# A change to a kernel

A Trainium2 kernel in Tile for eight cores. Each change is traced through the code before it is run; then its result is given, and at the end why.

## The inputs

From the reference program:

~~~python
kernel_name = 'mk_seq_preln_d1_jaxref_r8_d7b363'
_drawn_inputs = setup_float32
def setup_float32(seed: int=0):
    np.random.seed(seed)
    _w = jnp.asarray
    def _L0_attn_setup():
        import jax, jax.numpy as jnp
        import numpy as np
        NUM_HEADS = 16
        DIM = 128
        key = jax.random.key(0)
        kx, kwq, kbq, kwk, kbk = jax.random.split(key, 5)
        B, N, C = (2, 256, DIM)
        s = 1.0 / np.sqrt(C)
        return {'x': jax.random.normal(kx, (B, N, C), dtype=jnp.float32), 'Wq': jax.random.normal(kwq, (C, C), dtype=jnp.float32) * s, 'bq': jax.random.normal(kbq, (C,), dtype=jnp.float32) * 0.01, 'Wk': jax.random.normal(kwk, (C, C), dtype=jnp.float32) * s, 'bk': jax.random.normal(kbk, (C,), dtype=jnp.float32) * 0.01}
    _L0_attn_in = _L0_attn_setup()
    def _L0_ffn_setup():
        import jax, jax.numpy as jnp
        import numpy as np
        D_MODEL = 128
        N_EXPERTS = 8
        TOP_K = 2
        FFN_HIDDEN = 4 * D_MODEL
        key = jax.random.key(0)
        ks = jax.random.split(key, 6)
        def xavier(k, shape):
            fan_in, fan_out = (shape[-2], shape[-1])
            lim = jnp.sqrt(6.0 / (fan_in + fan_out))
            return jax.random.uniform(k, shape, jnp.float32, -lim, lim)
        x = jax.random.normal(ks[0], (4, 256, D_MODEL), jnp.float32)
        w_gate = xavier(ks[1], (N_EXPERTS, D_MODEL))
        W1 = xavier(ks[2], (N_EXPERTS, D_MODEL, FFN_HIDDEN))
        b1 = jnp.zeros((N_EXPERTS, FFN_HIDDEN), jnp.float32)
        W2 = xavier(ks[3], (N_EXPERTS, FFN_HIDDEN, D_MODEL))
        b2 = jnp.zeros((N_EXPERTS, D_MODEL), jnp.float32)
        return {'x': x, 'w_gate': w_gate, 'W1': W1, 'b1': b1, 'W2': W2, 'b2': b2}
    _L0_ffn_in = _L0_ffn_setup()
    _d = {'L0_attn_x': _L0_attn_in['x'], 'L0_attn_Wq': _L0_attn_in['Wq'], 'L0_attn_bq': _L0_attn_in['bq'], 'L0_attn_Wk': _L0_attn_in['Wk'], 'L0_attn_bk': _L0_attn_in['bk'], 'L0_ffn_w_gate': _L0_ffn_in['w_gate'], 'L0_ffn_W1': _L0_ffn_in['W1'], 'L0_ffn_b1': _L0_ffn_in['b1'], 'L0_ffn_W2': _L0_ffn_in['W2'], 'L0_ffn_b2': _L0_ffn_in['b2']}
    _x0 = _d['L0_attn_x']
    _d['L0_attn_x'] = jax.random.normal(jax.random.fold_in(jax.random.key(0), 1), (4, 512, 128), dtype=_x0.dtype)
    del _x0
    return _d
def setup_float32(seed=0):
    import zlib
    import numpy as np
    out = dict(_drawn_inputs(seed))
    spreads = {'L0_ffn_b1': (0.0, 0.1), 'L0_ffn_b2': (0.0, 0.1)}
    factors = {'L0_attn_bq': 37.686, 'L0_attn_bk': 3.684}
    for name, (base, spread) in spreads.items():
        noise = np.random.default_rng([zlib.crc32(name.encode()), seed]).standard_normal(out[name].shape)
        drawn = base * np.exp(spread * noise) if base else spread * noise
        out[name] = jnp.asarray(drawn.astype(out[name].dtype))
    for name, factor in factors.items():
        out[name] = (out[name] * factor).astype(out[name].dtype)
    return out
def setup_inputs():
    return {k: jnp.asarray(v).astype(jnp.bfloat16) for k, v in setup_float32(0).items()}
~~~

## The kernel

This version passes the check below.

~~~python
import numpy as np
import ml_dtypes
from concourse import mybir, bass
AF = mybir.ActivationFunctionType
ALU = mybir.AluOpType
AX = mybir.AxisListType
ET = mybir.EngineType
BF = mybir.dt.bfloat16
F32 = mybir.dt.float32
SCALE = 128.0 ** -0.5
EPS = 1e-5
def input_shard_spec():
    return {"L0_attn_x": (("core_a", "core_b"), None, None)}
def kernel(tc, ins, outs):
    nc = tc.nc
    out = outs[0]
    with (
        tc.sbuf_pool(name="cst", bufs=1) as cst,
        tc.sbuf_pool(name="wk", bufs=2) as wk,
        tc.sbuf_pool(name="wkp", bufs=3) as wkp,
        tc.psum_pool(name="ps_s", bufs=2) as ps_s,
        tc.psum_pool(name="ps_a", bufs=2) as ps_a,
        tc.psum_pool(name="ps_m", bufs=2) as ps_m,
    ):
        everyA = cst.tile([128, 8, 128], BF, name="everyA")
        everyB = cst.tile([128, 8, 128], BF, name="everyB")
        mineA = cst.tile([128, 128], BF, name="mineA")
        mineB = cst.tile([128, 128], BF, name="mineB")
        with tc.manual_schedule(engines={ET.PE, ET.Activation, ET.DVE, ET.Pool, ET.SP}):
            dsrc = cst.tile([128, 128], BF, name="dsrc")
            nc.vector.memset(dsrc[:], 1.0)
            ones = dsrc
            epst = cst.tile([128, 1], F32, name="epst")
            nc.vector.memset(epst[:], EPS)
            mhalf = cst.tile([128, 1], F32, name="mhalf")
            nc.vector.memset(mhalf[:], -0.5)
            brow = cst.tile([128, 2, 128], BF, name="brow")
            nc.vector.memset(brow[:], 0.0)
            bqm = cst.tile([128, 544], BF, name="bqm")
            nc.vector.memset(bqm[:], 0.0)
            wqm = cst.tile([128, 544], BF, name="wqm")
            nc.vector.memset(wqm[:], 0.0)
            half = nc.vector.snap(nc.vector.partition_id() % 2)
            x_sb = cst.tile([128, 2, 2, 128], BF, name="x_sb")
            nc.sync.dma_start(out=x_sb[:], in_=ins["L0_attn_x"][0].rearrange("(h p t) d -> p h t d", h=2, t=2))
            wkq = cst.tile([128, 2, 128], BF, name="wkq")
            c_dr = nc.inline_tensor(np.eye(128, dtype=np.float32).astype(ml_dtypes.bfloat16), name="c_ident")
            ident = cst.tile([128, 128], BF, name="ident")
            nc.sync.dma_start(out=ident[:], in_=c_dr[:, :])
            bkr = brow[:, 0, :]
            nc.sync.dma_start(out=brow[0:1, 1, :], in_=ins["L0_attn_bq"][:].unsqueeze(0))
            nc.sync.dma_start(out=brow[0:1, 0, :], in_=ins["L0_attn_bk"][:].unsqueeze(0))
            nc.sync.dma_start(out=wkq[:, 1, :], in_=ins["L0_attn_Wq"][:, :])
            nc.scalar.preload_act_table_set("natural_log_exp_and_others")
            nc.sync.dma_start(out=wkq[:, 0, :], in_=ins["L0_attn_Wk"][:, :])
            wg = cst.tile([8, 128], BF, name="wg")
            nc.sync.dma_start(out=wg[:], in_=ins["L0_ffn_w_gate"][:, :])
            b2t = cst.tile([8, 128], BF, name="b2t")
            nc.sync.dma_start(out=b2t[:], in_=ins["L0_ffn_b2"][:, :])
            b1r = cst.tile([64, 128], BF, name="b1r")
            for r in range(2):
                nc.sync.dma_start(out=b1r[32 * r:32 * r + 32, :], in_=ins["L0_ffn_b1"].rearrange("e (c p) -> (e c) p", c=4))
            w1 = cst.tile([128, 8, 512], BF, name="w1")
            nc.sync.dma_start(out=w1[:], in_=ins["L0_ffn_W1"].rearrange("e d h -> d e h"))
            w2 = cst.tile([128, 8, 4, 128], BF, name="w2")
            nc.sync.dma_start(out=w2[:], in_=ins["L0_ffn_W2"].rearrange("e (c p) d -> p e c d", c=4))
            kT = cst.tile([128, 4, 128], BF, name="kT")
            vaug = cst.tile([128, 4, 16, 10], BF, name="vaug")
            qm = cst.tile([128, 2, 4, 128], BF, name="qm")
            xown = cst.tile([128, 2, 128], BF, name="xown")
            def diag(a):
                return a.rearrange("p (j s) -> p j s", s=136)[:, :, 0:128].rearrange("p j (g c) -> p j g c", c=32)[:, :, :, 0:8]
            nc.gpsimd.memset(vaug[:, :, :, 8:10], 1.0)
            nc.gpsimd.tensor_copy(diag(bqm[0:1, :]), brow[0:1, 1, :].rearrange("p (g j d) -> p j g d", g=4, j=4))
            nc.gpsimd.tensor_copy(diag(wqm[:]), wkq[:, 1, :].rearrange("p (g j d) -> p j g d", g=4, j=4))
            def xs_v(i):
                return x_sb[:, bass.ds(half if i < 2 else 1 - half, 1), i % 2, :].squeeze(1)
            def dummy(o, n, start=False):
                while n > 0:
                    m = min(n, 512)
                    w = o.shape[-1]
                    m = min(m, w)
                    if m > 128:
                        m -= m % 128
                        nc.tensor.matmul(o[:, 0:m], lhsT=dsrc[:], rhs=dsrc[:].unsqueeze(1).to_broadcast([128, m // 128, 128]),
                                         start=start, stop=True, skip_group_check=True)
                    else:
                        nc.tensor.matmul(o[:, 0:m], lhsT=dsrc[:], rhs=dsrc[:, 0:m], start=start, stop=True, skip_group_check=True)
                    n -= m
            def dummy_ct(o, n):
                for cg in range(4):
                    nc.tensor.matmul(o[32 * cg:32 * cg + 32, 0:n], lhsT=dsrc[:, 0:32],
                                     rhs=dsrc[:, 0:64].unsqueeze(1).to_broadcast([128, n // 64, 64]), start=True, stop=True, skip_group_check=True)
            st = cst.tile([128, 4, 6], F32, name="st")
            mv = cst.tile([128, 4, 2], F32, name="mv")
            lg = cst.tile([128, 4], F32, name="lg")
            rs = cst.tile([128, 4], F32, name="rs")
            xn = cst.tile([128, 4, 128], BF, name="xn")
            xnT = cst.tile([128, 4, 128], BF, name="xnT")
            wup = ps_s.tile([128, 1024], F32, name="s")
            dummy(wup[:, 0:512], 3200, True)
            nc.vector.bn_stats(st[:, 0, :], xs_v(0))
            nc.vector.bn_stats(st[:, 1, :], xs_v(1))
            nc.vector.bn_aggr(mv[:, 0, :], st[:, 0, :])
            nc.scalar.activation(lg[:, 0:1], mv[:, 0, 1:2], AF.Ln, bias=epst[:])
            nc.scalar.activation(rs[:, 0:1], lg[:, 0:1], AF.Exp, scale=-0.5)
            nc.vector.bn_stats(st[:, 2, :], xs_v(2))
            nc.vector.bn_stats(st[:, 3, :], xs_v(3))
            for i in range(1, 4):
                nc.vector.bn_aggr(mv[:, i, :], st[:, i, :])
            nc.scalar.activation(lg[:, 1:4], mv[:, 1:4, 1], AF.Ln, bias=epst[:])
            nc.scalar.activation(rs[:, 1:4], lg[:, 1:4], AF.Exp, scale=-0.5)
            def norm(i):
                nc.vector.tensor_scalar(xn[:, i, :], xs_v(i), mv[:, i, 0:1], rs[:, i:i + 1], op0=ALU.subtract, op1=ALU.mult)
            norm(0)
            def q_proj(pq, j, js, t):
                nc.tensor.matmul(pq[:, j, :], lhsT=wqm[:, 128 * js:128 * js + 128], rhs=xnT[:, t, :],
                                 start=False, stop=True, skip_group_check=True)
            def q_bias(pq, j, js):
                nc.tensor.matmul(pq[:, j, :], lhsT=bqm[:, 128 * js:128 * js + 128], rhs=ones[:],
                                 start=(j == 0), stop=False, skip_group_check=True)
            pq = [ps_a.tile([128, 2, 128], F32, name="acc") for _ in range(2)]
            for b in range(2):
                for j in range(2):
                    q_bias(pq[b], j, 2 * b + j)
            pk = ps_m.tile([128, 2, 128], F32, name="m")
            nc.tensor.matmul(pk[:, 0, :], lhsT=bkr, rhs=ones[:], start=True, stop=False, skip_group_check=True)
            dummy(wup[:, 0:512], 128, True)
            pt0 = ps_m.tile([128, 128], BF, name="m")
            nc.tensor.transpose(pt0[:], xn[:, 0, :], ident[:])
            nc.vector.tensor_copy(xnT[:, 0, :], pt0[:])
            dummy(wup[:, 0:512], 384, True)
            nc.tensor.matmul(pk[:, 0, :], lhsT=wkq[:, 0, :], rhs=xnT[:, 0, :], start=False, stop=True, skip_group_check=True)
            for b in range(2):
                for j in range(2):
                    q_proj(pq[b], j, 2 * b + j, 0)
            norm(1)
            nc.scalar.activation(kT[:, 0, :], pk[:, 0, :], AF.Copy)
            nc.vector.tensor_copy(qm[:, 0, 0:2, :], pq[0][:])
            nc.scalar.activation(qm[:, 0, 2:4, :], pq[1][:], AF.Copy)
            def tile_T(i, n):
                pt = ps_m.tile([128, n, 128], BF, name="m")
                for k in range(n):
                    nc.tensor.transpose(pt[:, k, :], xn[:, i + k, :], ident[:])
                nc.vector.tensor_copy(xnT[:, i:i + n, :], pt[:])
            def tile_K(i, n):
                p = ps_m.tile([128, n, 128], F32, name="m")
                pf = p[:].rearrange("p a b -> p (a b)")
                nc.tensor.matmul(p[:], lhsT=bkr, rhs=ones[:].unsqueeze(1).to_broadcast([128, n, 128]), start=True, stop=False, skip_group_check=True)
                nc.tensor.matmul(pf, lhsT=wkq[:, 0, :], rhs=xnT[:, i:i + n, :].rearrange("p a b -> p (a b)"), start=False, stop=True, skip_group_check=True)
                nc.vector.tensor_copy(kT[:, i:i + n, :], p[:])
            def tile_V(i):
                p = ps_m.tile([128, 128], F32, name="m")
                nc.tensor.matmul(p[:], lhsT=ones[:], rhs=bkr, start=True, stop=False, skip_group_check=True)
                nc.tensor.matmul(p[:], lhsT=xnT[:, i, :], rhs=wkq[:, 0, :], start=False, stop=True, skip_group_check=True)
                nc.vector.tensor_copy(vaug[:, i, :, 0:8], p[:].rearrange("p (h d) -> p h d", d=8))
            def q_B(half_):
                p = ps_m.tile([128, 2, 128], F32, name="m")
                for j in range(2):
                    q_bias(p, j, 2 * half_ + j)
                for j in range(2):
                    q_proj(p, j, 2 * half_ + j, 1)
                nc.vector.tensor_copy(qm[:, 1, 2 * half_:2 * half_ + 2, :], p[:])
            tri = cst.tile([128, 8, 8], F32, name="tri")
            en = cst.tile([128, 8], F32, name="en")
            b1T = cst.tile([128, 32], F32, name="b1T")
            wgT = cst.tile([128, 8], BF, name="wgT")
            def late_const():
                nc.gpsimd.memset(tri[:], 0.0)
                for e in range(1, 8):
                    nc.gpsimd.memset(tri[:, e, 0:e], 1.0)
                nc.gpsimd.memset(en[:], float(np.exp(1.0)))
                pt = ps_m.tile([128, 8], BF, name="m")
                nc.tensor.transpose(pt[:], wg[:], ident[0:8, 0:8])
                nc.vector.tensor_copy(wgT[:], pt[:])
            def late_const2():
                pb = ps_m.tile([128, 32], BF, name="m")
                nc.tensor.transpose(pb[:], b1r[0:32, :], ident[0:32, 0:32])
                nc.vector.tensor_copy(b1T[:], pb[:])
                nc.vector.tensor_copy(xown[:, 0, :], xs_v(0))
                nc.vector.tensor_copy(xown[:, 1, :], xs_v(1))
            batches = [(t, kc, gp) for t in range(2) for kc in range(4) for gp in range(2)]
            DUMMY = {0: 256, 1: 256, 2: 256, 5: 448, 6: 448, 7: 192, 8: 192, 9: 448, 10: 448, 11: 384}
            stiles, ptiles, av, avd = {}, {}, {}, {}
            def emit_S(i):
                t, kc, gp = batches[i]
                s = ps_s.tile([128, 2, 4, 128], F32, name="s")
                for g2 in range(2):
                    g = 2 * gp + g2
                    nc.tensor.matmul(s[:, g2, :, :], lhsT=kT[32 * g:32 * g + 32, kc, :], rhs=qm[32 * g:32 * g + 32, t, :, :],
                                     start=True, stop=True, skip_group_check=True)
                stiles[i] = s
            def emit_exp(i):
                s = stiles[i]
                p = wkp.tile([128, 8, 128], BF, name="p")
                nc.scalar.activation(p[:], s[:].rearrange("p a b c -> p (a b) c"), AF.Exp, scale=SCALE)
                ptiles[i] = p
            xy = [None, None]
            def av_init(f):
                xy[f] = ps_a.tile([128, 2, 2, 128], F32, name="acc")
                nc.vector.memset(xy[f][:], 0.0)
            def emit_AV(i):
                t, kc, gp = batches[i]
                p = ptiles[i]
                for hh in range(8):
                    cg, j = hh % 4, hh // 4
                    nc.tensor.matmul(xy[gp][32 * cg:32 * cg + 9, t, j, :], lhsT=vaug[:, kc, 8 * gp + 4 * j + cg, 0:9], rhs=p[:, hh, :],
                                     start=False, stop=(kc == 3), skip_group_check=True)
            R = {}
            avs, avt = {}, {}
            def av_copy(t, f):
                if f == 0:
                    avs[t] = wk.tile([128, 4, 128], BF, name="avs")
                nc.vector.tensor_copy(avs[t][:, 2 * f:2 * f + 2, :], xy[f][:, t])
            def av_T(t, f):
                avt[t, f] = ps_m.tile([128, 2, 128], BF, name="m")
                for j in range(2):
                    nc.tensor.transpose(avt[t, f][:, j, :], avs[t][:, 2 * f + j, :], ident[:])
            def resid(t, f):
                if f == 0:
                    R[t] = {"x2": wk.tile([128, 128], F32, name="x2")}
                src = avt[t, f][:].rearrange("p j (g c) -> p j g c", c=32)
                rc = wk.tile([128, 2, 4], F32, name="rc")
                nc.vector.reciprocal(rc[:], src[:, :, :, 8])
                x2 = R[t]["x2"][:, 64 * f:64 * f + 64]
                nc.vector.tensor_tensor(out=x2.rearrange("p (j g c) -> p j g c", j=2, g=4), in0=src[:, :, :, 0:8],
                                        in1=rc[:].unsqueeze(3).to_broadcast([128, 2, 4, 8]), op=ALU.mult)
                nc.vector.tensor_tensor(out=x2, in0=x2, in1=xown[:, t, 64 * f:64 * f + 64], op=ALU.add)
            def ln2_a(t):
                r = R[t]
                st2 = wk.tile([128, 6], F32, name="st2")
                mv2 = wk.tile([128, 2], F32, name="mv2")
                nc.vector.bn_stats(st2[:], r["x2"][:])
                nc.vector.bn_aggr(mv2[:], st2[:])
                rs2 = wk.tile([128, 1], F32, name="rs2")
                ve2 = wk.tile([128, 1], F32, name="ve2")
                nc.vector.tensor_scalar(ve2[:], mv2[:, 1:2], EPS, None, op0=ALU.add)
                nc.gpsimd.tensor_tensor(out=rs2[:], in0=ve2[:], in1=mhalf[:], op=ALU.pow)
                r["mv"], r["rs"] = mv2, rs2
            def ln2_b(t):
                r = R[t]
                xn2 = wk.tile([128, 128], BF, name="xn2")
                nc.vector.tensor_scalar(xn2[:], r["x2"][:], r["mv"][:, 0:1], r["rs"][:], op0=ALU.subtract, op1=ALU.mult)
                r["xn"] = xn2
            def xT(t):
                r = R[t]
                p = ps_m.tile([128, 128], BF, name="m")
                nc.tensor.transpose(p[:], r["xn"][:], ident[:])
                r["xT"] = wk.tile([128, 128], BF, name="xn2T")
                nc.vector.tensor_copy(r["xT"][:], p[:])
            def gate_lg(t):
                r = R[t]
                lgp = ps_m.tile([128, 8], F32, name="m")
                nc.tensor.matmul(lgp[:], lhsT=r["xT"][:], rhs=wgT[:], start=True, stop=True, skip_group_check=True)
                lg2 = wk.tile([128, 8], F32, name="lg2")
                nc.vector.tensor_copy(lg2[:], lgp[:])
                mx = wk.tile([128, 1], F32, name="mx")
                nc.vector.reduce_max(mx[:], lg2[:], axis=AX.X)
                ls = wk.tile([128, 8], F32, name="ls")
                nc.vector.tensor_scalar(ls[:], lg2[:], mx[:], None, op0=ALU.subtract)
                ex = wk.tile([128, 8], F32, name="ex")
                nc.gpsimd.tensor_tensor(out=ex[:], in0=en[:], in1=ls[:], op=ALU.pow)
                r["lg"], r["ex"] = lg2, ex
            def gate_rank(t):
                r = R[t]
                e = nc.gpsimd if t == 0 else nc.vector
                lj = r["lg"][:].unsqueeze(1).to_broadcast([128, 8, 8])
                le = r["lg"][:].unsqueeze(2).to_broadcast([128, 8, 8])
                gt = wk.tile([128, 8, 8], F32, name="gt")
                nc.vector.tensor_tensor(out=gt[:], in0=lj, in1=le, op=ALU.is_gt)
                eq = wk.tile([128, 8, 8], F32, name="eq")
                nc.vector.tensor_tensor(out=eq[:], in0=lj, in1=le, op=ALU.is_equal)
                e.tensor_tensor(out=eq[:], in0=eq[:], in1=tri[:], op=ALU.mult)
                e.tensor_tensor(out=gt[:], in0=gt[:], in1=eq[:], op=ALU.add)
                r["gt"] = gt
            def gate_w(t):
                r = R[t]
                rk = wk.tile([128, 8], F32, name="rk")
                nc.vector.reduce_sum(rk[:], r["gt"][:], axis=AX.X)
                r["rk"] = rk
                sm = wk.tile([128, 1], F32, name="sm")
                nc.vector.reduce_sum(sm[:], r["ex"][:], axis=AX.X)
                rsm = wk.tile([128, 1], F32, name="rsm")
                nc.vector.reciprocal(rsm[:], sm[:])
                cw = wk.tile([128, 8], F32, name="cw")
                nc.vector.tensor_scalar(cw[:], r["rk"][:], 1.5, rsm[:], op0=ALU.is_lt, op1=ALU.mult)
                nc.vector.tensor_tensor(out=cw[:], in0=cw[:], in1=r["ex"][:], op=ALU.mult)
                cwb = wk.tile([128, 8], BF, name="cwb")
                nc.vector.tensor_copy(cwb[:], cw[:])
                r["cw"], r["cwb"] = cw, cwb
            def gate_b2a(t):
                r = R[t]
                pc = ps_m.tile([8, 128], BF, name="m")
                nc.tensor.transpose(pc[:], r["cwb"][:], ident[:])
                r["cwT"] = wk.tile([8, 128], BF, name="cwT")
                nc.vector.tensor_copy(r["cwT"][:], pc[:])
            def gate_b2b(t):
                r = R[t]
                r["pb"] = ps_m.tile([128, 128], F32, name="m")
                nc.tensor.matmul(r["pb"][:], lhsT=r["cwT"][:], rhs=b2t[:], start=True, stop=True, skip_group_check=True)
            def comb_b2(t):
                nacc = wk.tile([128, 128], F32, name="accs")
                nc.vector.tensor_tensor(out=nacc[:], in0=acc[t], in1=R[t]["pb"][:], op=ALU.add)
                acc[t] = nacc[:]
            def w1_bias(h, e, r):
                nc.tensor.matmul(h, lhsT=b1r[32 * r:32 * r + 32, :],
                                 rhs=ident[32 * r:32 * r + 32, 32 * r + 4 * e:32 * r + 4 * e + 4].unsqueeze(2).to_broadcast([32, 4, 128]),
                                 start=True, stop=False, skip_group_check=True)
            def w1_main(h, e, x2T, first=False):
                for c in range(4):
                    nc.tensor.matmul(h[:, c, :], lhsT=w1[:, e, 128 * c:128 * c + 128], rhs=x2T[:],
                                     start=(first and c == 0), stop=True, skip_group_check=True)
            hA = cst.tile([128, 8, 4, 128], BF, name="hA")
            preh = {}
            def preA(e):
                preA_pe(e)
                preA_dve(e)
            def preA_pe(e):
                h = ps_m.tile([128, 4, 128], F32, name="m")
                w1_main(h, e, R[0]["xT"], True)
                preh[e] = h
            def preA_dve(e):
                h = preh[e]
                nc.vector.tensor_tensor(out=hA[:, e, :, :], in0=h[:], in1=b1T[:, 4 * e:4 * e + 4].unsqueeze(2).to_broadcast([128, 4, 128]), op=ALU.add)
            hB = {}
            def w1_psum(t, q):
                h = ps_s.tile([128, 2, 4, 128], F32, name="s")
                for e2 in range(2):
                    w1_bias(h[:, e2], 2 * q + e2, e2)
                hB[t, q] = h
            def w1_go(t, q):
                for e2 in range(2):
                    w1_main(hB[t, q][:, e2], 2 * q + e2, R[t]["xT"])
            pre = {8: [lambda: av_T(0, 1), lambda: resid(0, 1), lambda: ln2_a(0), lambda: ln2_b(0)]}
            pre[12] = [lambda: gate_lg(0), lambda: gate_rank(0), lambda: preA(0)]
            extras = {
                0: [lambda: tile_V(1)],
                1: [lambda: tile_V(2)],
                2: [lambda: tile_V(3)],
                3: [lambda: q_B(0)],
                4: [lambda: q_B(1)],
                5: [late_const],
                6: [lambda: av_copy(0, 0), late_const2],
                7: [lambda: av_T(0, 0), lambda: av_copy(0, 1), lambda: resid(0, 0)],
                11: [lambda: xT(0)],
                13: [lambda: preA(1)],
                14: [lambda: av_copy(1, 0), lambda: preA(2)],
                15: [lambda: av_copy(1, 1), lambda: av_T(1, 0), lambda: resid(1, 0)],
            }
            tile_T(1, 1)
            dummy(wup[:, 0:512], 1152, True)
            emit_S(0)
            emit_S(1)
            emit_exp(0)
            norm(2)
            norm(3)
            tile_K(1, 1)
            av_init(0)
            tile_T(2, 2)
            tile_K(2, 2)
            tile_V(0)
            av_init(1)
            for i in range(16):
                if i + 1 < 16:
                    emit_exp(i + 1)
                if i + 2 < 16:
                    emit_S(i + 2)
                for f in pre.get(i, []):
                    f()
                emit_AV(i)
                if i in DUMMY:
                    dm = ps_m.tile([128, 512], F32, name="m")
                    dummy_ct(dm[:], DUMMY[i])
                for f in extras.get(i, []):
                    f()
            nc.scalar.preload_act_table(AF.Gelu)
            def w2_main(y, e4, e, ge, first):
                for c in range(4):
                    nc.tensor.matmul(y[:, e4, :], lhsT=ge[:, c, :], rhs=w2[:, e, c, :],
                                     start=(first and c == 0), stop=(c == 3), skip_group_check=True)
            def combine(t, y, e4, e, acc, mine):
                last = (t == 0 and e == 3) or (t == 1 and e == 7)
                nacc = mine[:] if last else wk.tile([128, 128], F32, name="accs")[:]
                nc.vector.scalar_tensor_tensor(out=nacc, in0=y[:, e4, :], scalar=R[t]["cw"][:, e:e + 1], in1=acc,
                                               op0=ALU.mult, op1=ALU.add)
                return nacc
            y = {}
            def gelu(t, q):
                ge = wkp.tile([128, 2, 4, 128], BF, name="ge")
                src = hA[:, 2 * q:2 * q + 2, :, :] if (t == 0 and q < 2) else hB[t, q][:]
                nc.scalar.activation(ge[:], src, AF.Gelu)
                return ge
            def w2_q(t, q, ge):
                new = (t, q // 2) not in y
                if new:
                    y[t, q // 2] = ps_a.tile([128, 4, 128], F32, name="acc")
                for e2 in range(2):
                    w2_main(y[t, q // 2], 2 * (q % 2) + e2, 2 * q + e2, ge[:, e2], new and e2 == 0)
            acc = {}
            def comb(t, q, mine):
                for e2 in range(2):
                    e = 2 * q + e2
                    acc[t] = combine(t, y[t, e // 4], e % 4, e, acc.get(t, R[t]["x2"][:]), mine)
            preA_pe(3)
            w1_psum(0, 2)
            av_T(1, 1)
            resid(1, 1)
            ln2_a(1)
            preA_dve(3)
            ln2_b(1)
            w1_go(0, 2)
            w1_psum(0, 3)
            w1_go(0, 3)
            ge = {}
            for q in (0, 2, 3, 1):
                ge[q] = gelu(0, q)
            w2_q(0, 0, ge[0])
            w2_q(0, 2, ge[2])
            xT(1)
            gate_w(0)
            w1_psum(1, 0)
            w1_go(1, 0)
            gate_lg(1)
            gate_b2a(0)
            comb(0, 0, mineA)
            gate_rank(1)
            comb(0, 2, mineA)
            w1_psum(1, 1)
            w2_q(0, 3, ge[3])
            gate_b2b(0)
            comb_b2(0)
            w1_go(1, 1)
            comb(0, 3, mineA)
            w2_q(0, 1, ge[1])
            comb(0, 1, mineA)
            gate_w(1)
            for q in range(4):
                ge = gelu(1, q)
                if q + 2 < 4:
                    w1_psum(1, q + 2)
                    w1_go(1, q + 2)
                if q == 1:
                    gate_b2a(1)
                w2_q(1, q, ge)
                if q == 1:
                    gate_b2b(1)
                    comb(1, 0, mineB)
                    comb(1, 1, mineB)
                    comb_b2(1)
                elif q:
                    comb(1, q, mineB)
        ov = out.rearrange("b (h p t) d -> p (b h) t d", h=2, t=2)
        for t, (mn, ev) in enumerate(((mineA, everyA), (mineB, everyB))):
            with tc.collective(replica_groups=[list(range(8))], shared_outs=[ev[:]], sems=1) as cc:
                (recv,) = cc.sems
                cc.remote_dma_broadcast_einops(ev[:], mn[:], remote_sem=recv, repeat="R p f -> S p R f")
                cc.wait_inc(recv, 16, acquire=[ev[:]])
            nc.sync.dma_start(out=ov[:, :, t, :], in_=ev[:])
~~~

## The check

Each version is built for the chip and then run in the instruction-level simulator with its race detector on. The run must end, and the outputs must be finite and agree with the reference within bounds. A version can fail by a data race, a semaphore race, a deadlock, NaN or inf, wrong values, a read of memory that it has not written, or a refusal by the build. The simulator fills memory that was never written with NaN and refuses most reads of bytes that still belong to an earlier tile. Tile gives a tile its slot at its first write; tiles of one tag take their slots in the order in which the code first writes them, while other ready work may be reordered; a deadlock over slots is found when the kernel is built. The race detector takes semaphore waits and drains, with what follows from them, as order. Queue order serves between TensorE's matmuls and transposes, except in the row-tile case below; on another engine it does not order a compute instruction's write after an earlier compute instruction's read, whatever the distance. It also counts as data races, when nothing orders them, two engines on one PSUM bank and 32-partition quadrant, reads included; two matmuls from different row tiles of one tiling mode into one bank and quadrant; and two Pool instructions in which different Q7 cores both read or both write the same 16 partitions, the cores being counted from each operand's start partition. A wait on an engine's compute instruction covers its earlier compute instructions. Most reads of SBUF or PSUM bytes last written under another tensor's name are refused, padding included.

## Change 1, to the kernel above

~~~diff
--- before.py
+++ after.py
@@ -17,7 +17,7 @@
     with (
         tc.sbuf_pool(name="cst", bufs=1) as cst,
         tc.sbuf_pool(name="wk", bufs=2) as wk,
-        tc.sbuf_pool(name="wkp", bufs=3) as wkp,
+        tc.sbuf_pool(name="wkp", bufs=4) as wkp,
         tc.psum_pool(name="ps_s", bufs=2) as ps_s,
         tc.psum_pool(name="ps_a", bufs=2) as ps_a,
         tc.psum_pool(name="ps_m", bufs=2) as ps_m,
@@ -213,19 +213,19 @@
                     avs[t] = wk.tile([128, 4, 128], BF, name="avs")
                 nc.vector.tensor_copy(avs[t][:, 2 * f:2 * f + 2, :], xy[f][:, t])
             def av_T(t, f):
-                avt[t, f] = ps_m.tile([128, 2, 128], BF, name="m")
+                if f == 0:
+                    avt[t] = ps_m.tile([128, 4, 128], BF, name="m")
                 for j in range(2):
-                    nc.tensor.transpose(avt[t, f][:, j, :], avs[t][:, 2 * f + j, :], ident[:])
-            def resid(t, f):
-                if f == 0:
-                    R[t] = {"x2": wk.tile([128, 128], F32, name="x2")}
-                src = avt[t, f][:].rearrange("p j (g c) -> p j g c", c=32)
-                rc = wk.tile([128, 2, 4], F32, name="rc")
+                    nc.tensor.transpose(avt[t][:, 2 * f + j, :], avs[t][:, 2 * f + j, :], ident[:])
+            def resid(t):
+                x2t = wk.tile([128, 128], F32, name="x2")
+                R[t] = {"x2": x2t}
+                src = avt[t][:].rearrange("p j (g c) -> p j g c", c=32)
+                rc = wk.tile([128, 4, 4], F32, name="rc")
                 nc.vector.reciprocal(rc[:], src[:, :, :, 8])
-                x2 = R[t]["x2"][:, 64 * f:64 * f + 64]
-                nc.vector.tensor_tensor(out=x2.rearrange("p (j g c) -> p j g c", j=2, g=4), in0=src[:, :, :, 0:8],
-                                        in1=rc[:].unsqueeze(3).to_broadcast([128, 2, 4, 8]), op=ALU.mult)
-                nc.vector.tensor_tensor(out=x2, in0=x2, in1=xown[:, t, 64 * f:64 * f + 64], op=ALU.add)
+                nc.vector.tensor_tensor(out=x2t[:].rearrange("p (j g c) -> p j g c", j=4, g=4), in0=src[:, :, :, 0:8],
+                                        in1=rc[:].unsqueeze(3).to_broadcast([128, 4, 4, 8]), op=ALU.mult)
+                nc.vector.tensor_tensor(out=x2t[:], in0=x2t[:], in1=xown[:, t, :], op=ALU.add)
             def ln2_a(t):
                 r = R[t]
                 st2 = wk.tile([128, 6], F32, name="st2")
@@ -299,9 +299,9 @@
                 r["pb"] = ps_m.tile([128, 128], F32, name="m")
                 nc.tensor.matmul(r["pb"][:], lhsT=r["cwT"][:], rhs=b2t[:], start=True, stop=True, skip_group_check=True)
             def comb_b2(t):
-                nacc = wk.tile([128, 128], F32, name="accs")
-                nc.vector.tensor_tensor(out=nacc[:], in0=acc[t], in1=R[t]["pb"][:], op=ALU.add)
-                acc[t] = nacc[:]
+                nacc = wk.tile([128, 128], F32, name="accs0")
+                nc.vector.tensor_tensor(out=nacc[:], in0=acc[t][0], in1=R[t]["pb"][:], op=ALU.add)
+                acc[t][0] = nacc[:]
             def w1_bias(h, e, r):
                 nc.tensor.matmul(h, lhsT=b1r[32 * r:32 * r + 32, :],
                                  rhs=ident[32 * r:32 * r + 32, 32 * r + 4 * e:32 * r + 4 * e + 4].unsqueeze(2).to_broadcast([32, 4, 128]),
@@ -331,22 +331,9 @@
             def w1_go(t, q):
                 for e2 in range(2):
                     w1_main(hB[t, q][:, e2], 2 * q + e2, R[t]["xT"])
-            pre = {8: [lambda: av_T(0, 1), lambda: resid(0, 1), lambda: ln2_a(0), lambda: ln2_b(0)]}
-            pre[12] = [lambda: gate_lg(0), lambda: gate_rank(0), lambda: preA(0)]
-            extras = {
-                0: [lambda: tile_V(1)],
-                1: [lambda: tile_V(2)],
-                2: [lambda: tile_V(3)],
-                3: [lambda: q_B(0)],
-                4: [lambda: q_B(1)],
-                5: [late_const],
-                6: [lambda: av_copy(0, 0), late_const2],
-                7: [lambda: av_T(0, 0), lambda: av_copy(0, 1), lambda: resid(0, 0)],
-                11: [lambda: xT(0)],
-                13: [lambda: preA(1)],
-                14: [lambda: av_copy(1, 0), lambda: preA(2)],
-                15: [lambda: av_copy(1, 1), lambda: av_T(1, 0), lambda: resid(1, 0)],
-            }
+            def D(n):
+                dm = ps_m.tile([128, 512], F32, name="m")
+                dummy_ct(dm[:], n)
             tile_T(1, 1)
             dummy(wup[:, 0:512], 1152, True)
             emit_S(0)
@@ -354,101 +341,136 @@
             emit_exp(0)
             norm(2)
             norm(3)
+            av_init(0)
             tile_K(1, 1)
-            av_init(0)
             tile_T(2, 2)
+            av_init(1)
             tile_K(2, 2)
-            tile_V(0)
-            av_init(1)
-            for i in range(16):
-                if i + 1 < 16:
-                    emit_exp(i + 1)
-                if i + 2 < 16:
-                    emit_S(i + 2)
-                for f in pre.get(i, []):
+            steps = {
+                2: [lambda: tile_V(0)],
+                3: [lambda: emit_AV(0), lambda: D(192), lambda: tile_V(1)],
+                4: [lambda: emit_AV(1), lambda: D(192), lambda: tile_V(2)],
+                5: [lambda: emit_AV(2), lambda: D(192), lambda: tile_V(3)],
+                6: [lambda: emit_AV(3), lambda: q_B(0)],
+                7: [lambda: emit_AV(4), lambda: q_B(1)],
+                8: [lambda: emit_AV(5), lambda: emit_AV(6), lambda: D(192), lambda: av_copy(0, 0)],
+                9: [lambda: emit_AV(7), lambda: D(384), late_const, lambda: av_copy(0, 1)],
+                10: [lambda: av_T(0, 0), lambda: av_T(0, 1), lambda: resid(0), lambda: ln2_a(0), lambda: emit_AV(8), lambda: D(192)],
+                11: [lambda: emit_AV(9), lambda: D(448), late_const2],
+                12: [lambda: ln2_b(0), lambda: emit_AV(10), lambda: D(448)],
+                13: [lambda: emit_AV(11), lambda: D(320), lambda: xT(0)],
+                14: [lambda: gate_lg(0), lambda: gate_rank(0), lambda: preA(0), lambda: emit_AV(12)],
+                15: [lambda: emit_AV(13), lambda: preA(1)],
+            }
+            for i in range(2, 16):
+                emit_exp(i - 1)
+                emit_S(i)
+                for f in steps[i]:
                     f()
-                emit_AV(i)
-                if i in DUMMY:
-                    dm = ps_m.tile([128, 512], F32, name="m")
-                    dummy_ct(dm[:], DUMMY[i])
-                for f in extras.get(i, []):
-                    f()
+            emit_exp(15)
+            emit_AV(14)
+            av_copy(1, 0)
+            w1_psum(0, 2)
+            emit_AV(15)
+            av_copy(1, 1)
+            w1_go(0, 2)
+            av_T(1, 0)
+            av_T(1, 1)
+            resid(1)
+            ln2_a(1)
+            gate_w(0)
+            ln2_b(1)
             nc.scalar.preload_act_table(AF.Gelu)
-            def w2_main(y, e4, e, ge, first):
-                for c in range(4):
-                    nc.tensor.matmul(y[:, e4, :], lhsT=ge[:, c, :], rhs=w2[:, e, c, :],
-                                     start=(first and c == 0), stop=(c == 3), skip_group_check=True)
-            def combine(t, y, e4, e, acc, mine):
-                last = (t == 0 and e == 3) or (t == 1 and e == 7)
-                nacc = mine[:] if last else wk.tile([128, 128], F32, name="accs")[:]
-                nc.vector.scalar_tensor_tensor(out=nacc, in0=y[:, e4, :], scalar=R[t]["cw"][:, e:e + 1], in1=acc,
-                                               op0=ALU.mult, op1=ALU.add)
-                return nacc
-            y = {}
+            y, acc, gel, cnt = {}, {}, {}, [0]
+            def gelu_later(t, q):
+                return lambda: gelu(t, q)
             def gelu(t, q):
-                ge = wkp.tile([128, 2, 4, 128], BF, name="ge")
-                src = hA[:, 2 * q:2 * q + 2, :, :] if (t == 0 and q < 2) else hB[t, q][:]
-                nc.scalar.activation(ge[:], src, AF.Gelu)
-                return ge
-            def w2_q(t, q, ge):
-                new = (t, q // 2) not in y
-                if new:
-                    y[t, q // 2] = ps_a.tile([128, 4, 128], F32, name="acc")
+                g = wkp.tile([128, 2, 4, 128], BF, name="ge")
+                src = hA[:, 2 * q:2 * q + 2, :, :] if (t == 0 and q == 0) else hB[t, q][:]
+                nc.scalar.activation(g[:], src, AF.Gelu)
+                gel[t, q] = g
+            def w2_q(t, q):
+                g = gel[t, q]
+                pool, nm = ((ps_a, "acc"), (ps_a, "acc"), (ps_m, "m"))[cnt[0] % 3]
+                cnt[0] += 1
+                y[t, q] = pool.tile([128, 2, 128], F32, name=nm)
                 for e2 in range(2):
-                    w2_main(y[t, q // 2], 2 * (q % 2) + e2, 2 * q + e2, ge[:, e2], new and e2 == 0)
-            acc = {}
-            def comb(t, q, mine):
-                for e2 in range(2):
-                    e = 2 * q + e2
-                    acc[t] = combine(t, y[t, e // 4], e % 4, e, acc.get(t, R[t]["x2"][:]), mine)
-            preA_pe(3)
-            w1_psum(0, 2)
-            av_T(1, 1)
-            resid(1, 1)
-            ln2_a(1)
-            preA_dve(3)
-            ln2_b(1)
-            w1_go(0, 2)
+                    for c in range(4):
+                        nc.tensor.matmul(y[t, q][:, e2, :], lhsT=g[:, e2, c, :], rhs=w2[:, 2 * q + e2, c, :],
+                                         start=(e2 == 0 and c == 0), stop=(c == 3), skip_group_check=True)
+            def stt(t, q, e2, in1, dst):
+                sc = R[t]["cw"][:, 2 * q + e2:2 * q + e2 + 1]
+                if in1 is None:
+                    nc.vector.tensor_scalar(dst, y[t, q][:, e2, :], sc, None, op0=ALU.mult)
+                else:
+                    nc.vector.scalar_tensor_tensor(out=dst, in0=y[t, q][:, e2, :], scalar=sc, in1=in1, op0=ALU.mult, op1=ALU.add)
+            def comb(t, q, mine=None):
+                a = acc.setdefault(t, [R[t]["x2"][:], None])
+                if mine is None:
+                    for e2 in range(2):
+                        n = wk.tile([128, 128], F32, name="accs%d" % e2)
+                        stt(t, q, e2, a[e2], n[:])
+                        a[e2] = n[:]
+                else:
+                    n = wk.tile([128, 128], F32, name="accs0")
+                    stt(t, q, 0, a[0], n[:])
+                    stt(t, q, 1, n[:], mine[:])
+            def merge(t):
+                a = acc[t]
+                n = wk.tile([128, 128], F32, name="accs0")
+                nc.vector.tensor_tensor(out=n[:], in0=a[0], in1=a[1], op=ALU.add)
+                a[0], a[1] = n[:], None
             w1_psum(0, 3)
             w1_go(0, 3)
             ge = {}
             for q in (0, 2, 3, 1):
-                ge[q] = gelu(0, q)
-            w2_q(0, 0, ge[0])
-            w2_q(0, 2, ge[2])
+                ge[q] = gelu_later(0, q)
+            ge[0]()
+            ge[2]()
+            w2_q(0, 0)
+            w1_psum(0, 1)
+            w1_go(0, 1)
+            ge[3]()
+            ge[1]()
             xT(1)
-            gate_w(0)
             w1_psum(1, 0)
+            gate_lg(1)
             w1_go(1, 0)
-            gate_lg(1)
+            gate_rank(1)
+            gelu(1, 0)
+            comb(0, 0)
+            w1_psum(1, 1)
+            w1_go(1, 1)
+            gelu(1, 1)
+            w2_q(0, 2)
+            comb(0, 2)
             gate_b2a(0)
-            comb(0, 0, mineA)
-            gate_rank(1)
-            comb(0, 2, mineA)
-            w1_psum(1, 1)
-            w2_q(0, 3, ge[3])
+            w2_q(0, 3)
             gate_b2b(0)
+            w1_psum(1, 2)
+            w1_go(1, 2)
+            gelu(1, 2)
             comb_b2(0)
-            w1_go(1, 1)
-            comb(0, 3, mineA)
-            w2_q(0, 1, ge[1])
+            comb(0, 3)
+            w2_q(0, 1)
+            merge(0)
             comb(0, 1, mineA)
+            w2_q(1, 0)
+            w1_psum(1, 3)
+            w1_go(1, 3)
+            gelu(1, 3)
             gate_w(1)
-            for q in range(4):
-                ge = gelu(1, q)
-                if q + 2 < 4:
-                    w1_psum(1, q + 2)
-                    w1_go(1, q + 2)
-                if q == 1:
-                    gate_b2a(1)
-                w2_q(1, q, ge)
-                if q == 1:
-                    gate_b2b(1)
-                    comb(1, 0, mineB)
-                    comb(1, 1, mineB)
-                    comb_b2(1)
-                elif q:
-                    comb(1, q, mineB)
+            w2_q(1, 1)
+            gate_b2a(1)
+            comb(1, 0)
+            comb(1, 1)
+            w2_q(1, 2)
+            gate_b2b(1)
+            comb_b2(1)
+            comb(1, 2)
+            w2_q(1, 3)
+            merge(1)
+            comb(1, 3, mineB)
         ov = out.rearrange("b (h p t) d -> p (b h) t d", h=2, t=2)
         for t, (mn, ev) in enumerate(((mineA, everyA), (mineB, everyB))):
             with tc.collective(replica_groups=[list(range(8))], shared_outs=[ev[:]], sems=1) as cc:
~~~

### Trace

1. The diff, in order.
- `wkp` goes from 3 to 4 buffers (tags `p`, `ge`).
- `av_T`/`resid` use one `ps_m` tile `avt[t]` `[128, 4, 128]` BF and one full-width `x2`, with `rc` `[128, 4, 4]`.
- `comb_b2` writes `accs0` and the list `acc[t]`.
- `pre`/`extras` go, and `D(n)` takes a `ps_m` tile.
- `av_init(0)` and `av_init(1)` move earlier, and `tile_V(0)` moves into the loop.
- `steps` 2..15 reorder AV, V, Q, late constants, residual and gate.
- A new tail has `w1_psum(0, 2)` between AVs, `y[t, q]` per pair alternating between `ps_a` and `ps_m`, `accs0/accs1`, and `merge`.

2. `p` slots. `emit_exp(k)` runs at step k+1 and needs the tile of `p(k-4)` read. AV(0) is at step 3 and exp(4) at step 5. In the middle, exp(9) is at step 10 and AV(5) at step 8. Last, exp(15) follows step 15 and AV(11) is at 13. Four buffers suffice, so the growth from 3 has a purpose.

3. `ps_s` slots: does any first write precede the read that frees the slot? In the loop S(i) needs exp(i-2), which was emitted one step earlier. `w1_psum(0, 2)` needs exp(14), emitted at step 15. `w1_psum(0, 3)` needs exp(15). `w1_psum(0, 1)` needs the gelu of (0, 2), and `ge[2]()` is above it. (1, 0) needs `ge[3]()`, (1, 1) needs `ge[1]()`, (1, 2) needs `gelu(1, 0)`, and (1, 3) needs `gelu(1, 1)`. All of these stand earlier, so there is no cycle here.

4. `ps_a` slots: pq0, pq1, xy0, xy1, then `cnt % 3` gives y(0,0), y(0,2), y(0,1), y(1,0), y(1,2), y(1,3). y(0,0) needs `av_copy(1, 0)` and y(0,2) needs `av_copy(1, 1)`, both before the tail. y(0,1) needs `comb(0, 0)`, y(1,0) needs `comb(0, 2)`, y(1,2) needs `comb(0, 1)`, and y(1,3) needs `comb(1, 0)`. Each is printed earlier. The moved `av_init` calls follow the copies of `pq` into `qm`.

5. `ps_m` slots late: xT(1), lgp, pc(0), y(0,3), pb(0), y(1,1), pc(1), pb(1). pb(0) needs pc(0), which is copied to `cwT` in `gate_b2a`. y(1,1) needs pb(0), read by `comb_b2(0)`. pb(1) needs pc(1), copied to `cwT` in `gate_b2a(1)` above. These hold as well. PSUM totals are unchanged: `avt[t]` is 4 × 128 × 2 = 1024 bytes, and `y` is 1024 bytes.

6. Attention data order. AV(0) at step 3 reads `vaug` chunk 0, written by `tile_V(0)` at step 2. AV(2) at 5 reads chunk 1 (step 3), AV(4) at 7 reads chunk 2 (step 4), and AV(6) at 8 reads chunk 3 (step 5). S(8) at step 8 reads `qm[:, 1]`, written by `q_B` at 6 and 7. `av_copy(0, 0)` follows AV(6) and `av_copy(0, 1)` follows AV(7). AV matmuls use `start=False` on a bank set to 0.0; the Trainium skill's PSUM page says that a zero seed is right whether the written-bit is set or clear.

7. `resid` shapes. `src` is `p 4 4 32`, column 8 gives `[128, 4, 4]`, and the product covers 4 × 4 × 8 = 128 columns of `x2t`. The old code placed half f at column 64f with j of 2, so the index 2f+j matches. Only one tensor input comes from PSUM, so the operands are legal.

8. Who writes the operands of `resid(0)`? It is at step 10: `[lambda: av_T(0, 0), lambda: av_T(0, 1), lambda: resid(0), lambda: ln2_a(0), ...]`. Its last line reads `in1=xown[:, t, :]` with t = 0. `xown` is declared in `cst` near `qm`, with no write there. The only writes are in `late_const2`: `nc.vector.tensor_copy(xown[:, 0, :], xs_v(0))` and the one for index 1.

9. Where is `late_const2` called now? Before the change it was in `extras[6]`, ahead of `resid(0, 0)` in `extras[7]`. In `steps` it is in entry 11: `11: [lambda: emit_AV(9), lambda: D(448), late_const2]`. Entry 9 holds `late_const`, which of the constants writes only `tri`, `en` and `wgT`. The loop `for i in range(2, 16)` runs entry 10 before entry 11, so the read of `xown[:, 0, :]` is traced before any write of it.

10. Could something rescue that read? Could dependency tracking put the copy ahead? The tracking records accesses in the order in which the code makes them; the later copy would become a write after this read, not its producer. Both are `nc.vector` instructions inside `manual_schedule` with `ET.DVE` named. The other `steps` entries and the code ahead of the loop contain no second write of `xown`. The lambdas are called in list order. At its first read `xown` has no written bytes, and since a slot comes at the first write, perhaps no slot. Nothing closes this.

11. The other moved constants: `b1T` (step 11) is first read by `preA(0)` at 14, and `wgT` (step 9) by `gate_lg(0)` at 14. `tri` and `en` come at step 9 and are used at 14. `resid(1)` reads `xown[:, 1, :]` after step 11. `hA` is read only for e = 0, 1, written at 14 and 15. Only the residual of tile 0 is early.

12. Tail names: `acc[0]` is set by `comb(0, 0)` before `comb_b2(0)`. `accs0` and `accs1` have two buffers; each new `accs0` is written while reading its predecessor, two tiles in all. `a[1]` is None only for the first `comb`, which takes the `tensor_scalar` branch. `gate_w(0)` precedes these. This part is sound.

13. Weighing: slots, PSUM order and the tail hold on the printed lines. The one fault is certain on every schedule: `resid(0)` takes `xown` before `late_const2` has written it. The forecast is a read of memory never written, reported at that read; should the read be let through, NaN would follow in `x2`, which comes later.

Verdict before the run: it reads memory that it has not written, or goes out of bounds (chance of passing: 3 in 100).

### Result

The version read memory that it had not written, or went out of bounds.

~~~text
concourse.bass_interp.WorkerFailure: Worker process crashed during simulation: 1 (exit code 1), 2 (exit code 1), 3 (exit code 1), 4 (exit code 1), 5 (exit code 1), 6 (exit code 1), 7 (exit code 1), 8 (exit code 1)
Worker 1 raised RuntimeError: Attempt to read data for sbuf tensor xown_156 (id: 27) accessed memory that's uninitialized
(The other workers' errors are in this exception's `raised`, and on stderr.)
~~~

## Trying a fix

Step 9 of the trace found this: `xown_156`, refused on all eight cores, is the `xown` that `resid(0)` reads in entry 10, while `late_const2` first writes it in entry 11. The repair calls `late_const2` in entry 8, keeping the new schedule.

~~~diff
--- before.py
+++ after.py
@@ -354,8 +354,8 @@
                 6: [lambda: emit_AV(3), lambda: q_B(0)],
                 7: [lambda: emit_AV(4), lambda: q_B(1)],
-                8: [lambda: emit_AV(5), lambda: emit_AV(6), lambda: D(192), lambda: av_copy(0, 0)],
+                8: [lambda: emit_AV(5), lambda: emit_AV(6), lambda: D(192), lambda: av_copy(0, 0), late_const2],
                 9: [lambda: emit_AV(7), lambda: D(384), late_const, lambda: av_copy(0, 1)],
                 10: [lambda: av_T(0, 0), lambda: av_T(0, 1), lambda: resid(0), lambda: ln2_a(0), lambda: emit_AV(8), lambda: D(192)],
-                11: [lambda: emit_AV(9), lambda: D(448), late_const2],
+                11: [lambda: emit_AV(9), lambda: D(448)],
                 12: [lambda: ln2_b(0), lambda: emit_AV(10), lambda: D(448)],
                 13: [lambda: emit_AV(11), lambda: D(320), lambda: xT(0)],
~~~

Both `xown` copies now stand two entries ahead of `resid(0)`, and `b1T` is still ready before `preA(0)`. The tile `pb` takes its `ps_m` slot earlier, after `q_B(1)` has been copied out, and is itself copied out at once, so no slot cycle appears. Space is unchanged. The remaining risk is a second fault in the reordered tail that the early stop hid; its slots and sums recount cleanly. Chance of passing: 88 in 100.

The patched version passed the check.

The pass confirms that `xown` is written before `resid(0)` and that no second fault hid behind the stop; the patched version was not run on a chip. The patch cures the fault and keeps all of the change except the place of `late_const2` in the table. Entry 9, or entry 10 ahead of `resid(0)`, would supply the same order. "refused on all eight cores" says too much: eight workers crashed, but only worker 1's printed error names `xown_156`.

## Why change 1 failed

The rule comes from the code's order and the message: a read must follow the write of its bytes. The passing kernel was protected because `late_const2` stood in `extras` entry 6 and `resid(0, 0)` in entry 7.

A chip would be harmed: the add would take whatever bytes SBUF held as the residual input of tile 0, giving wrong outputs with no error (not run). The Trainium skill's PSUM page says that the VectorE queue is strict FIFO, so the later copy could not get ahead.

The trace in hindsight. The forecast was right. Steps 8 and 9 decided it.

Step 2 is too general in "`emit_exp(k)` runs at step k+1": exp(0) is emitted before the loop and, as the step itself says later, exp(15) after it. Its "so the growth from 3 has a purpose" does not follow for `p`: AV(k-3) also stands ahead of exp(k) for every k from 3 to 15, so three buffers would pass the same count. Step 12 is false in "`a[1]` is None only for the first `comb`": `merge` sets it to None again before the `comb` with `mine`, which is harmless because that branch does not read `a[1]`. Its "each new `accs0` is written while reading its predecessor" fails for the first one of each t, which reads `x2`.

Three smaller slips change no conclusion. Step 1's "alternating between `ps_a` and `ps_m`" is not what `cnt[0] % 3` does: it gives two tiles of `ps_a`, then one of `ps_m`. Step 3's "emitted one step earlier" fails for S(2), whose exp(0) stands before the loop. Step 4's "both before the tail" does not fit the tail of step 1: `av_copy(1, 1)` stands after `w1_psum(0, 2)`, though both copies stand ahead of the first `w2_q`.

The result settles step 10's doubt whether tracking could rescue the read: it did not. The pass of the patched version agrees with the slot counts of steps 3 to 5.

To carry over. When a schedule table is rewritten and a setup helper that writes several tiles moves to a new entry, list every tile it writes and check that the first reader of each comes after the helper, in a later entry or further on in the same one.
